# A change to a kernel

A Trainium2 kernel in Tile for eight cores. Each change is traced through the code before it is run; then its result is given, and at the end why.

## The inputs

From the reference program:

~~~python
kernel_name = 'mk_cond_seq_d1_seqx_r4_31f89e'
~~~

The reference program's inputs, by name, type and shape, before any split over the cores:

~~~text
x: bfloat16 [8, 512, 256]
cond_2048: bfloat16 [8, 512]
mask_BxSx1_fk1: bfloat16 [8, 512, 1]
L0_cond_ln_w: bfloat16 [256]
L0_cond_ln_b: bfloat16 [256]
L0_cond_Wq: bfloat16 [256, 256]
L0_cond_bq: bfloat16 [256]
L0_cond_Wk: bfloat16 [256, 256]
L0_cond_bk: bfloat16 [256]
L0_cond_Wv: bfloat16 [256, 256]
L0_cond_bv: bfloat16 [256]
L0_cond_W_emb: bfloat16 [512, 512]
L0_cond_b_emb: bfloat16 [512]
L0_cond_ln2_w: bfloat16 [256]
L0_cond_ln2_b: bfloat16 [256]
L0_cond_W_out: bfloat16 [256, 256]
L0_cond_b_out: bfloat16 [256]
~~~

## The kernel

This version passes the check below.

~~~python
from concourse import mybir, bass
from concourse.replica_groups import get_cc_xor_peer_info
BF = mybir.dt.bfloat16
F32 = mybir.dt.float32
I32 = mybir.dt.int32
ALU = mybir.AluOpType
ACTF = mybir.ActivationFunctionType
AX = mybir.AxisListType
ENG = mybir.EngineType
EPS = 1e-5
def input_shard_spec():
    b = ("core_a", "core_b", "hbm")
    return {
        "x": (b, None, None),
        "cond_2048": (b, None),
        "mask_BxSx1_fk1": (b, None, None),
    }
def accumulate(nc, items, start=True, stop=True, reopen=False):
    for i, (o, l, r) in enumerate(items):
        nc.tensor.matmul(o, l, r, start=start and i == 0, stop=stop and i == len(items) - 1, skip_group_check=reopen)
ORDER = """
st_.V.0 st_.V.1 ag.V.0 ag.V.1 st_.V.3 mcp.P st_.V.2 pw.G.0 kmask.P.0 mc_.A ag.V.3 ag.V.2 kmask.P.1 xn_.V.1
pw.G.1 xn_.V.0 xT.P.1 xn_.V.3 vcp.P xT.P.0 xn_.V.2 vb.P.1 vc_.A xev.V.0.1 xev.A.0.0 xT.P.3 xT.P.2 vb.P.0
xev.A.1.0 xev.V.1.1 qb.P.0 vmm.P.0 ce_.A kmm.P.0.0 kmm.P.0.1 vmm.P.1 kmax.V.0 kmm.P.1.0 vev.A.1 kmm.P.1.1
qmm.P.0 G_.G.0 kmax.V.1 qb.P.1 kexp.A.0 qmm.P.1 vmm.P.2 cr_.V vev.V.0 vmm.P.3 kexp.A.1 G_.G.1 ktr.P.0 qred.V.1
qmm.P.2 vev.A.3 qred.V.0 ktr.P.1 vev.A.2 qmm.P.3 ekev.V.0 qsub.P.0 ekev.A.1 qsub.P.1 qred.V.2 vcp2.P attmm.P.0
qexp.A.1 qred.V.3 attmm.P.1 qexp.A.0 vc2_.V qtr.P.1 arec.V.0 qsub.P.3 vc2p.G arec.V.1 ep.P aev.V.0 eqev.A.1
aev.V.1 qexp.A.3 qtr.P.0 em_.V ymm.P.1 eqev.A.0 qtr.P.3 dA_.V.0 dA_.G.1 qsub.P.2 yrec.V.1 Bt.G eqev.A.3 ymm.P.0
ymul.V.1 abc.P Bb_.G qexp.A.2 opre.P.3 yrec.V.0 dB_.G.0 abcev.A ysq.V.1 dB_.G.1 qtr.P.2 load.A opre.P.0 ymean.V.1
ymul.V.0 bpre.P.1 pwy.G.1 ymm.P.3 z_.V.1 bpre.P.0 d.G.1 opre.P.1 ysq.V.0 yTr.P.1 yrec.V.3 ymean.V.0 sil.A.1
ymul.V.3 pwy.G.0 eqev.A.2 z_.V.0 om.P.1 d.G.0 ymm.P.2 ysq.V.3 oev.A.1 yTr.P.0 bpre.P.3 yrec.V.2 opre.P.2
ymean.V.3 sil.A.0 ymul.V.2 pwy.G.3 z_.V.3 om.P.0 d.G.3 bpre.P.2 ysq.V.2 oev.A.0 yTr.P.3 ymean.V.2 sil.A.3 z_.V.2
pwy.G.2 om.P.3 d.V.2 oev.A.3 yTr.P.2 sil.A.2 om.P.2 oev.A.2
"""
def kernel(tc, ins, outs):
    nc = tc.nc
    out = outs[0]
    P = "L0_cond_"
    x = ins["x"]
    V, A, T, G, S = nc.vector, nc.scalar, nc.tensor, nc.gpsimd, nc.sync
    with tc.sbuf_pool(name="sb", bufs=1) as sb, tc.tile_pool(
        name="ps", bufs=1, space=bass.MemoryType.PSUM
    ) as ps:
        def tile(shape, dt, name):
            return sb.tile(shape, dt, name=name)
        tiles = {}
        def bank(name, b, shape, dt=F32):
            if name not in tiles:
                tiles[name] = ps.tile(shape, dt, tag=f"b{b}", name=name)
            return tiles[name]
        recv = [tile([128, 8, 256], BF, f"recv{t}") for t in range(4)]
        ot = [tile([128, 256], BF, f"ot{t}") for t in range(4)]
        with tc.manual_schedule(engines={ENG.PE, ENG.DVE, ENG.Activation, ENG.SP, ENG.Pool}):
            xs = [tile([128, 256], BF, "x0"), tile([128, 256], BF, "x1"), tile([128, 2, 256], BF, "x23")]
            xv = x[0].rearrange("(t p) d -> p t d", p=128)
            S.dma_start(out=xs[0][:], in_=xv[:, 0])
            S.dma_start(out=xs[1][:], in_=xv[:, 1])
            S.dma_start(out=xs[2][:], in_=xv[:, 2:4])
            X = [xs[0][:], xs[1][:], xs[2][:, 0], xs[2][:, 1]]
            vr = tile([8, 128], BF, "vr")
            vr2 = tile([8, 128], BF, "vr2")
            def rows(t, r0, name, n, eng):
                src = ins[name] if name.startswith(P) else ins[name][0]
                eng.dma_start(out=t[r0 : r0 + n, :], in_=src.rearrange("(c p) -> c p", p=128))
            def wload(name, n=2, w=256):
                t = tile([128, n, w], BF, name)
                S.dma_start(out=t[:], in_=ins[P + name].rearrange("(c p) d -> p c d", p=128))
                return t
            def bload(name):
                t = tile([128, 256], BF, name + "_b")
                S.dma_start(out=t[:], in_=ins[P + name].rearrange("(o d) -> o d", o=1).broadcast_to([128, 256]))
                return t
            wz = tile([128, 256], BF, "wz")
            mb = tile([128, 512], BF, "mb")
            V.memset(wz[:], 0.0)
            V.memset(mb[32:64, :], 1.0)
            V.memset(mb[64:128, :], 1.0)
            S.dma_start(out=mb[0:32, :], in_=ins["mask_BxSx1_fk1"][0].rearrange("t o -> o t").broadcast_to([32, 512]))
            Wk = wload("Wk")
            bvb = bload("bv")
            bqb = bload("bq")
            Wv = wload("Wv")
            Wq = wload("Wq")
            We = wload("W_emb", 4, 512)
            Wo = wload("W_out")
            bob = bload("b_out")
            pid = S.partition_id()
            A.preload_act_table_set("exp_and_others")
            rows(vr, 0, P + "ln_w", 2, G)
            rows(vr, 2, P + "ln_b", 2, G)
            rows(vr, 4, "cond_2048", 4, G)
            ident = tile([128, 128], BF, "ident")
            G.memset(ident[:], 0.0)
            G.affine_select(out=ident[:], in_=ident[:], compare_op=ALU.not_equal, fill=1.0,
                            base=0, pattern=[[-1, 128]], channel_multiplier=1)
            row0 = tile([128, 128], BF, "row0")
            V.memset(row0[:], 0.0)
            V.memset(row0[0:1, :], 1.0)
            mrow = tile([128, 128], BF, "mrow")
            V.memset(mrow[:], 0.0)
            V.memset(mrow[0:1, :], 1.0e6)
            V.memset(mrow[32:33, :], -1.0e6)
            mhalf = tile([128, 2], F32, "mhalf")
            V.memset(mhalf[:], -0.5)
            ones = tile([128, 128], BF, "ones")
            V.memset(ones[:], 1.0)
            vs = tile([128, 4, 2, 130], BF, "vs")
            V.memset(vs[:, :, :, 128:130], 1.0)
            bmask = tile([128, 128], BF, "bmask")
            att = [tile([128, 132], BF, f"att{c}") for c in range(2)]
            def late_consts():
                rows(vr2, 0, P + "b_emb", 4, G)
                rows(vr2, 4, P + "ln2_w", 2, G)
                rows(vr2, 6, P + "ln2_b", 2, G)
                G.memset(bmask[:], 0.0)
                for h in range(4):
                    G.memset(bmask[32 * h : 32 * h + 32, 32 * h : 32 * h + 32], 1.0)
                for c in range(2):
                    G.memset(att[c][:, 128:132], 0.0)
                    for h in range(4):
                        G.memset(att[c][32 * h : 32 * h + 32, 128 + h : 129 + h], 1.0)
            wp = bank("wp", 6, [128, 256])
            for i in range(14):
                T.matmul(wp[:], wz[:, 0:128], wz[:], start=True, stop=True)
            mc = tile([128, 4], F32, "mc")
            st = [tile([128, 6], F32, f"st{t}") for t in range(4)]
            mv = [tile([128, 2, 2], F32, f"mv{h}") for h in range(2)]
            rs = [tile([128, 2], F32, f"rs{h}") for h in range(2)]
            xn = [tile([128, 256], BF, f"xn{t}") for t in range(4)]
            vc = tile([128, 8], F32, "vc")
            xnT = [[tile([128, 256], BF, f"xnT{h}{c}") for c in range(2)] for h in range(2)]
            ce = tile([128, 4], F32, "ce")
            cr = tile([128, 4], F32, "cr")
            cs = tile([128, 4], BF, "cs")
            em = tile([128, 4], F32, "em")
            Bb = tile([128, 2], F32, "Bb")
            dA = [tile([128, 128], BF, f"dA{c}") for c in range(2)]
            dB = [tile([128, 128], BF, f"dB{c}") for c in range(2)]
            Abc = tile([128, 256], BF, "Abc")
            vc2 = tile([128, 8], F32, "vc2")
            nk = [tile([128, 1], F32, f"nk{c}") for c in range(2)]
            rk = [tile([128, 1], F32, f"rk{c}") for c in range(2)]
            ekT = [tile([128, 512], BF, f"ekT{c}") for c in range(2)]
            ek = [tile([128, 4, 128], BF, f"ek{c}") for c in range(2)]
            mq = [tile([128, 8], BF, f"mq{t}") for t in range(4)]
            eqn = [tile([128, 256], BF, f"eqn{t}") for t in range(4)]
            eqT = [tile([128, 2, 128], BF, f"eqT{t}") for t in range(4)]
            rq = [tile([128, 2, 4], F32, f"rq{t}") for t in range(4)]
            y = [tile([128, 2, 4, 32], BF, f"y{t}") for t in range(4)]
            sty = [tile([128, 6], F32, f"sty{t}") for t in range(4)]
            mvy = [tile([128, 2], F32, f"mvy{t}") for t in range(4)]
            r2 = [tile([128, 1], F32, f"r2{t}") for t in range(4)]
            z = [tile([128, 256], BF, f"z{t}") for t in range(4)]
            dg = [tile([128, 128], BF, f"dg{t}") for t in range(4)]
            hT = [tile([128, 2, 128], BF, f"hT{t}") for t in range(4)]
            def kT(c):
                return bank(f"kT{c}", c, [128, 512])
            def xp(h, c):
                return bank(f"xp{h}{c}", 2 + h if c else 6 + h, [128, 256], BF)
            def vp(h):
                return bank(f"vp{h}", 4 + h, [128, 2, 256])
            def qp(h):
                return bank(f"qp{h}", 2 + h, [128, 2, 256])
            def ekp(c):
                return bank(f"ekp{c}", 6 + c, [128, 4, 128], BF)
            def eqp(t):
                return bank(f"eqp{t}", 4 + t % 2, [128, 2, 128], BF)
            def ap(c):
                return bank(f"ap{c}", c, [128, 129])
            def yp(t):
                return bank(f"yp{t}", t % 2, [128, 2, 132])
            def yT(t):
                return bank(f"yT{t}", 6 + t % 2, [128, 2, 128])
            def opt(t):
                return bank(f"op{t}", (2, 3, 4, 5)[t], [128, 256])
            def lx(t, f):
                return xnT[t // 2][f][:, 128 * (t % 2) : 128 * (t % 2) + 128]
            def yf(t):
                return y[t][:].rearrange("p c h d -> p (c h d)")
            def diag(e, o, col):
                if e == "A":
                    A.activation(o[:], ident[:], ACTF.Copy, scale=col)
                else:
                    (G if e == "G" else V).tensor_scalar(o[:], ident[:], col, None, ALU.mult)
            S2 = {}
            def step(f):
                S2[f.__name__] = f
            @step
            def st_(e, t):
                V.bn_stats(st[t][:], X[t])
            @step
            def ag(e, t):
                V.bn_aggr(mv[t // 2][:, t % 2], st[t][:])
            @step
            def pw(e, h):
                G.tensor_scalar(rs[h][:], mv[h][:, :, 1], EPS, None, ALU.add)
                G.tensor_tensor(rs[h][:], rs[h][:], mhalf[:], ALU.pow)
                if h == 1:
                    late_consts()
            @step
            def xn_(e, t):
                V.tensor_scalar(xn[t][:], X[t], mv[t // 2][:, t % 2, 0:1], rs[t // 2][:, t % 2 : t % 2 + 1], ALU.subtract, ALU.mult)
            @step
            def mcp(e):
                p = bank("mcp", 6, [128, 4])
                accumulate(nc, [(p[:, t : t + 1], mb[:, 128 * t : 128 * t + 128], row0[:, 0:1]) for t in range(4)])
            @step
            def mc_(e):
                A.copy(mc[:], tiles["mcp"][:])
            @step
            def kmask(e, c):
                accumulate(nc, [(kT(c)[:], mrow[:], mb[:])], stop=False)
            @step
            def vcp(e):
                T.transpose(bank("vcp", 7, [128, 8], BF)[:], vr[:], ident[0:8, 0:8])
            @step
            def vc_(e):
                (A.copy if e == "A" else V.tensor_copy)(vc[:], tiles["vcp"][:])
            @step
            def xT(e, t):
                for c in range(2):
                    T.transpose(xp(t // 2, c)[:, 128 * (t % 2) : 128 * (t % 2) + 128], xn[t][:, 128 * c : 128 * c + 128], ident[:])
            @step
            def xev(e, h, c):
                if e == "A":
                    A.activation(xnT[h][c][:], xp(h, c)[:], ACTF.Identity, bias=vc[:, 2 + c : 3 + c], scale=vc[:, c : c + 1])
                else:
                    V.tensor_scalar(xnT[h][c][:], xp(h, c)[:], vc[:, c : c + 1], vc[:, 2 + c : 3 + c], ALU.mult, ALU.add)
            @step
            def vb(e, h):
                accumulate(nc, [(vp(h)[:, j], row0[:], bvb[:]) for j in range(2)], stop=False)
            @step
            def qb(e, h):
                accumulate(nc, [(qp(h)[:, j], row0[:], bqb[:]) for j in range(2)], stop=False)
            @step
            def kmm(e, c, h):
                accumulate(nc, [(kT(c)[:, 256 * h : 256 * h + 256], Wk[:, f, 128 * c : 128 * c + 128], xnT[h][f][:])
                                for f in range(2)], start=False, stop=h == 1)
            @step
            def vmm(e, t):
                accumulate(nc, [(vp(t // 2)[:, t % 2], lx(t, f), Wv[:, f]) for f in range(2)], start=False, stop=t % 2 == 1)
            @step
            def qmm(e, t):
                accumulate(nc, [(qp(t // 2)[:, t % 2], lx(t, f), Wq[:, f]) for f in range(2)], start=False, stop=t % 2 == 1)
            @step
            def vev(e, t):
                o, i = vs[:, t, :, 0:128], vp(t // 2)[:, t % 2].rearrange("p (c l) -> p c l", c=2)
                if e == "A":
                    A.activation(o, i, ACTF.Copy, scale=mc[:, t : t + 1])
                else:
                    V.tensor_scalar(o, i, mc[:, t : t + 1], None, ALU.mult)
            @step
            def kmax(e, c):
                V.tensor_reduce(nk[c][:], kT(c)[:], AX.X, ALU.max, negate=True)
            @step
            def kexp(e, c):
                A.activation(ekT[c][:], kT(c)[:], ACTF.Exp, bias=nk[c][:])
            @step
            def ktr(e, c):
                for t in range(4):
                    T.transpose(ekp(c)[:, t], ekT[c][:, 128 * t : 128 * t + 128], ident[:])
            @step
            def ekev(e, c):
                (A.copy if e == "A" else V.tensor_copy)(ek[c][:], ekp(c)[:])
            @step
            def attmm(e, c):
                for t in range(4):
                    T.matmul(ap(c)[:], ek[c][:, t], vs[:, t, c, 0:129], start=t == 0, stop=t == 3)
            @step
            def arec(e, c):
                V.reciprocal(rk[c][:], ap(c)[:, 128:129])
            @step
            def aev(e, c):
                V.scalar_tensor_tensor(att[c][:, 0:128], ap(c)[:, 0:128], rk[c][:], bmask[:], ALU.mult, ALU.mult)
            @step
            def qred(e, t):
                V.tensor_reduce(mq[t][:], qp(t // 2)[:, t % 2].rearrange("p (h d) -> p h d", d=32), AX.X, ALU.max, negate=True)
            @step
            def qsub(e, t):
                T.matmul(qp(t // 2)[:, t % 2].rearrange("p (h d) -> p h d", d=32), ident[:],
                         mq[t][:].unsqueeze(2).to_broadcast([128, 8, 32]), start=False, stop=True, skip_group_check=True)
            @step
            def qexp(e, t):
                A.activation(eqn[t][:], qp(t // 2)[:, t % 2], ACTF.Exp)
            @step
            def qtr(e, t):
                for c in range(2):
                    T.transpose(eqp(t)[:, c], eqn[t][:, 128 * c : 128 * c + 128], ident[:])
            @step
            def eqev(e, t):
                (A.copy if e == "A" else V.tensor_copy)(eqT[t][:], eqp(t)[:])
            @step
            def ymm(e, t):
                accumulate(nc, [(yp(t)[:, c], eqT[t][:, c], att[c][:]) for c in range(2)])
            @step
            def yrec(e, t):
                V.reciprocal(rq[t][:], yp(t)[:, :, 128:132])
            @step
            def ymul(e, t):
                V.tensor_tensor(y[t][:], yp(t)[:, :, 0:128].rearrange("p c (h d) -> p c h d", d=32),
                                rq[t][:].unsqueeze(3).to_broadcast([128, 2, 4, 32]), ALU.mult)
            @step
            def ysq(e, t):
                V.bn_stats(sty[t][:], yf(t))
            @step
            def ymean(e, t):
                V.bn_aggr(mvy[t][:], sty[t][:])
            @step
            def pwy(e, t):
                G.tensor_scalar(r2[t][:], mvy[t][:, 1:2], EPS, None, ALU.add)
                G.tensor_tensor(r2[t][:], r2[t][:], mhalf[:, 0:1], ALU.pow)
            @step
            def z_(e, t):
                (G if e == "G" else V).scalar_tensor_tensor(z[t][:], yf(t), mvy[t][:, 0:1], Abc[:], ALU.subtract, ALU.mult)
            @step
            def d(e, t):
                diag(e, dg[t], r2[t][:])
            @step
            def bpre(e, t):
                accumulate(nc, [(yT(t)[:, c], dB[c][:], ones[:]) for c in range(2)], stop=False)
            @step
            def yTr(e, t):
                accumulate(nc, [(yT(t)[:, c], z[t][:, 128 * c : 128 * c + 128], dg[t][:]) for c in range(2)], start=False)
            @step
            def opre(e, t):
                accumulate(nc, [(opt(t)[:], ident[:], X[t]), (opt(t)[:], row0[:], bob[:])], stop=False)
            @step
            def sil(e, t):
                A.activation(hT[t][:], yT(t)[:], ACTF.Silu)
            @step
            def om(e, t):
                accumulate(nc, [(opt(t)[:], hT[t][:, c], Wo[:, c]) for c in range(2)], start=False)
            @step
            def oev(e, t):
                (A.copy if e == "A" else V.tensor_copy)(ot[t][:], opt(t)[:])
            @step
            def load(e):
                A.preload_act_table(ACTF.Silu)
            @step
            def ce_(e):
                A.activation(ce[:], vc[:, 4:8], ACTF.Exp, scale=-1.0)
            @step
            def cr_(e):
                V.reciprocal(cr[:], ce[:])
            @step
            def vcp2(e):
                T.transpose(bank("vcp2", 6, [128, 8], BF)[:], vr2[:], ident[0:8, 0:8])
            @step
            def vc2_(e):
                V.tensor_copy(vc2[:], tiles["vcp2"][:])
            @step
            def ep(e):
                p = bank("ep", 7, [128, 4])
                accumulate(nc, [(p[:, j : j + 1], We[:, f, 128 * j : 128 * j + 128], cs[:, f : f + 1])
                                for j in range(4) for f in range(4)])
            @step
            def vc2p(e):
                G.tensor_scalar(vc2[:, 0:2], vc2[:, 0:2], 1.0, None, ALU.add)
            @step
            def em_(e):
                V.tensor_tensor(em[:], tiles["ep"][:], vc2[:, 0:4], ALU.add)
            @step
            def G_(e, i):
                if i == 0:
                    G.tensor_scalar(ce[:], ce[:], 1.0, None, ALU.add)
                else:
                    G.tensor_tensor(cs[:], vc[:, 4:8], cr[:], ALU.mult)
            @step
            def dA_(e, c):
                (G if e == "G" else V).tensor_scalar(dA[c][:], ident[:], em[:, c : c + 1], vc2[:, 4 + c : 5 + c], ALU.mult, ALU.mult)
            @step
            def abc(e):
                p = bank("abc", 7, [128, 256])
                accumulate(nc, [(p[:, 128 * c : 128 * c + 128], ones[:], dA[c][:]) for c in range(2)])
            @step
            def abcev(e):
                (A.copy if e == "A" else V.tensor_copy)(Abc[:], tiles["abc"][:])
            @step
            def Bt(e):
                (G if e == "G" else V).tensor_tensor(Bb[:], em[:, 0:2], vc2[:, 6:8], ALU.mult)
            @step
            def Bb_(e):
                (G if e == "G" else V).tensor_tensor(Bb[:], Bb[:], em[:, 2:4], ALU.add)
            @step
            def dB_(e, c):
                diag(e, dB[c], Bb[:, c : c + 1])
            for item in ORDER.split():
                nm, eng, *args = item.split(".")
                S2[nm](eng, *map(int, args))
        groups = ((1, 4), (4, 8))
        with tc.collective(
            replica_groups=[list(range(8))], shared_outs=[r[:] for r in recv], sems=8
        ) as cc:
            for arm in tc.SwitchCoreId([mybir.EngineType.Pool], n=128):
                rank = arm.logical % 8
                if rank == 0:
                    cc.wait_entry_barrier(synchronizes=[r[:] for r in recv])
                    for t in (1, 0, 3, 2):
                        for g, (lo, hi) in enumerate(groups):
                            tot = sum(
                                bin(get_cc_xor_peer_info(arm.logical, r, node_id_4=arm.node_id_4).peer_dma_mask).count("1")
                                for r in range(lo, hi)
                            )
                            cc.wait_inc(cc.sems[2 * t + g], tot, acquire=[recv[t][:, lo:hi]])
                else:
                    info = get_cc_xor_peer_info(arm.logical, rank, node_id_4=arm.node_id_4)
                    g = 0 if rank < 4 else 1
                    for t in (1, 0, 3, 2):
                        cc.remote_dma(recv[t][:, rank, :], ot[t][:], remote_sem=cc.sems[2 * t + g], pid=info.peer_pid,
                                      routing_id=info.peer_routing_id, dma_engine_mask=info.peer_dma_mask)
        with tc.If(pid == 0):
            for t in (1, 0, 3, 2):
                ov = out[:, 128 * t : 128 * t + 128, :].rearrange("b p d -> p b d")
                S.dma_start(out=ov[:, 0], in_=ot[t][:])
                for lo, hi in groups:
                    S.dma_start(out=ov[:, lo:hi], in_=recv[t][:, lo:hi])
~~~

## The check

Each version is built for the chip and then run in the instruction-level simulator with its race detector on. The run must end, and the outputs must be finite and agree with the reference within bounds. A version can fail by a data race, a semaphore race, a deadlock, NaN or inf, wrong values, a read of memory that it has not written, or a refusal by the build. The simulator fills memory that was never written with NaN and refuses most reads of bytes that still belong to an earlier tile. Tile gives a tile its slot at its first write; tiles of one tag take their slots in the order in which the code first writes them, while other ready work may be reordered; a deadlock over slots is found when the kernel is built. The race detector takes semaphore waits and drains, with what follows from them, as order. Queue order serves between TensorE's matmuls and transposes, except in the row-tile case below; on another engine it does not order a compute instruction's write after an earlier compute instruction's read, whatever the distance. It also counts as data races, when nothing orders them, two engines on one PSUM bank and 32-partition quadrant, reads included; two matmuls from different row tiles of one tiling mode into one bank and quadrant; and two Pool instructions in which different Q7 cores both read or both write the same 16 partitions, the cores being counted from each operand's start partition. A wait on an engine's compute instruction covers its earlier compute instructions. Most reads of SBUF or PSUM bytes last written under another tensor's name are refused, padding included.

## Change 1, to the kernel above

~~~diff
--- before.py
+++ after.py
@@ -19,18 +19,19 @@
     for i, (o, l, r) in enumerate(items):
         nc.tensor.matmul(o, l, r, start=start and i == 0, stop=stop and i == len(items) - 1, skip_group_check=reopen)
 ORDER = """
-st_.V.0 st_.V.1 ag.V.0 ag.V.1 st_.V.3 mcp.P st_.V.2 pw.G.0 kmask.P.0 mc_.A ag.V.3 ag.V.2 kmask.P.1 xn_.V.1
-pw.G.1 xn_.V.0 xT.P.1 xn_.V.3 vcp.P xT.P.0 xn_.V.2 vb.P.1 vc_.A xev.V.0.1 xev.A.0.0 xT.P.3 xT.P.2 vb.P.0
-xev.A.1.0 xev.V.1.1 qb.P.0 vmm.P.0 ce_.A kmm.P.0.0 kmm.P.0.1 vmm.P.1 kmax.V.0 kmm.P.1.0 vev.A.1 kmm.P.1.1
-qmm.P.0 G_.G.0 kmax.V.1 qb.P.1 kexp.A.0 qmm.P.1 vmm.P.2 cr_.V vev.V.0 vmm.P.3 kexp.A.1 G_.G.1 ktr.P.0 qred.V.1
-qmm.P.2 vev.A.3 qred.V.0 ktr.P.1 vev.A.2 qmm.P.3 ekev.V.0 qsub.P.0 ekev.A.1 qsub.P.1 qred.V.2 vcp2.P attmm.P.0
-qexp.A.1 qred.V.3 attmm.P.1 qexp.A.0 vc2_.V qtr.P.1 arec.V.0 qsub.P.3 vc2p.G arec.V.1 ep.P aev.V.0 eqev.A.1
-aev.V.1 qexp.A.3 qtr.P.0 em_.V ymm.P.1 eqev.A.0 qtr.P.3 dA_.V.0 dA_.G.1 qsub.P.2 yrec.V.1 Bt.G eqev.A.3 ymm.P.0
-ymul.V.1 abc.P Bb_.G qexp.A.2 opre.P.3 yrec.V.0 dB_.G.0 abcev.A ysq.V.1 dB_.G.1 qtr.P.2 load.A opre.P.0 ymean.V.1
-ymul.V.0 bpre.P.1 pwy.G.1 ymm.P.3 z_.V.1 bpre.P.0 d.G.1 opre.P.1 ysq.V.0 yTr.P.1 yrec.V.3 ymean.V.0 sil.A.1
-ymul.V.3 pwy.G.0 eqev.A.2 z_.V.0 om.P.1 d.G.0 ymm.P.2 ysq.V.3 oev.A.1 yTr.P.0 bpre.P.3 yrec.V.2 opre.P.2
-ymean.V.3 sil.A.0 ymul.V.2 pwy.G.3 z_.V.3 om.P.0 d.G.3 bpre.P.2 ysq.V.2 oev.A.0 yTr.P.3 ymean.V.2 sil.A.3 z_.V.2
-pwy.G.2 om.P.3 d.V.2 oev.A.3 yTr.P.2 sil.A.2 om.P.2 oev.A.2
+st_.V.0 st_.V.1 ag.V.0 ag.V.1 st_.V.3 ln.A.0 mcp.P st_.V.2 kmask.P.0 ex.A.0 mc_.A ag.V.3 ag.V.2 kmask.P.1
+xn_.V.1 ln.A.1 xn_.V.0 vcp.P ex.A.1 xT.P.1 vb.P.0 vc_.A xn_.V.3 xT.P.0 xn_.V.2 vb.P.1 xev.A.0.0 xT.P.3
+xev.V.0.1 xT.P.2 qb.P.1 xev.V.1.1 qb.P.0 vmm.P.0 xev.V.1.0 vmm.P.1 kmm.P.0.0 vev.V.0 kmm.P.0.1 kmm.P.1.0
+kmax.V.0 kmm.P.1.1 vev.A.1 qmm.P.2 qmm.P.0 kmax.V.1 vcp2.P kexp.A.0 qmm.P.3 qmm.P.1 vc2_.V qred.V.3 vmm.P.2
+kexp.A.1 vc2p.G vmm.P.3 qred.V.1 ktr.P.0 ce_.A qred.V.0 vev.A.3 ktr.P.1 G_.G.0 ekev.V.0 qsub.P.3 vev.A.2
+qsub.P.0 qsub.P.1 ekev.V.1 qexp.A.3 attmm.P.0 cr_.V qexp.A.0 qred.V.2 attmm.P.1 G_.G.1 qexp.A.1 qtr.P.0
+arec.V.0 ep.P arec.V.1 aev.V.0 eqev.A.0 aev.V.1 qtr.P.1 qsub.P.2 em_.V eqev.A.1 ymm.P.0 dA_.V.0 Bt.G qexp.A.2
+dA_.G.1 yrec.V.0 ymm.P.1 Bb_.V ymul.V.0 qtr.P.2 dB_.A.1 abc.P yrec.V.1 opre.P.1 eqev.V.2 ysq.A.0 yu.G.0
+ymul.V.1 dB_.G.0 ymm.P.2 abcev.A opre.P.2 cv_.V.0 ymean.V.0 load.A ysq.V.1 pwy.G.0 opre.P.0 z_.V.0 qtr.P.3
+bpre.P.1 yu.G.1 bpre.P.0 d.V.0 ymean.G.1 yrec.V.2 cv_.G.1 eqev.V.3 yTr.P.0 pwy.G.1 ymul.V.2 ymm.P.3 sil.A.0
+z_.V.1 ysq.A.2 yu.G.2 om.P.0 ymean.G.2 d.V.1 yrec.V.3 cv_.V.2 oev.A.0 yTr.P.1 ymul.V.3 bpre.P.2 pwy.G.2
+sil.A.1 z_.V.2 ysq.A.3 yu.G.3 om.P.1 d.V.2 ymean.G.3 cv_.V.3 yTr.P.2 oev.A.1 z_.V.3 opre.P.3 pwy.G.3 sil.A.2
+bpre.P.3 om.P.2 d.V.3 yTr.P.3 oev.A.2 sil.A.3 om.P.3 oev.A.3
 """
 def kernel(tc, ins, outs):
     nc = tc.nc
@@ -57,8 +58,8 @@
             S.dma_start(out=xs[1][:], in_=xv[:, 1])
             S.dma_start(out=xs[2][:], in_=xv[:, 2:4])
             X = [xs[0][:], xs[1][:], xs[2][:, 0], xs[2][:, 1]]
-            vr = tile([8, 128], BF, "vr")
-            vr2 = tile([8, 128], BF, "vr2")
+            vr = tile([4, 128], BF, "vr")
+            vr2 = tile([12, 128], BF, "vr2")
             def rows(t, r0, name, n, eng):
                 src = ins[name] if name.startswith(P) else ins[name][0]
                 eng.dma_start(out=t[r0 : r0 + n, :], in_=src.rearrange("(c p) -> c p", p=128))
@@ -85,10 +86,9 @@
             Wo = wload("W_out")
             bob = bload("b_out")
             pid = S.partition_id()
-            A.preload_act_table_set("exp_and_others")
+            A.preload_act_table_set("natural_log_exp_and_others")
             rows(vr, 0, P + "ln_w", 2, G)
             rows(vr, 2, P + "ln_b", 2, G)
-            rows(vr, 4, "cond_2048", 4, G)
             ident = tile([128, 128], BF, "ident")
             G.memset(ident[:], 0.0)
             G.affine_select(out=ident[:], in_=ident[:], compare_op=ALU.not_equal, fill=1.0,
@@ -100,8 +100,10 @@
             V.memset(mrow[:], 0.0)
             V.memset(mrow[0:1, :], 1.0e6)
             V.memset(mrow[32:33, :], -1.0e6)
-            mhalf = tile([128, 2], F32, "mhalf")
+            mhalf = tile([128, 1], F32, "mhalf")
             V.memset(mhalf[:], -0.5)
+            epsc = tile([128, 1], F32, "epsc")
+            V.memset(epsc[:], EPS)
             ones = tile([128, 128], BF, "ones")
             V.memset(ones[:], 1.0)
             vs = tile([128, 4, 2, 130], BF, "vs")
@@ -109,6 +111,7 @@
             bmask = tile([128, 128], BF, "bmask")
             att = [tile([128, 132], BF, f"att{c}") for c in range(2)]
             def late_consts():
+                rows(vr2, 8, "cond_2048", 4, G)
                 rows(vr2, 0, P + "b_emb", 4, G)
                 rows(vr2, 4, P + "ln2_w", 2, G)
                 rows(vr2, 6, P + "ln2_b", 2, G)
@@ -119,15 +122,17 @@
                     G.memset(att[c][:, 128:132], 0.0)
                     for h in range(4):
                         G.memset(att[c][32 * h : 32 * h + 32, 128 + h : 129 + h], 1.0)
+            late_consts()
             wp = bank("wp", 6, [128, 256])
             for i in range(14):
                 T.matmul(wp[:], wz[:, 0:128], wz[:], start=True, stop=True)
             mc = tile([128, 4], F32, "mc")
             st = [tile([128, 6], F32, f"st{t}") for t in range(4)]
             mv = [tile([128, 2, 2], F32, f"mv{h}") for h in range(2)]
+            lnv = [tile([128, 2], F32, f"lnv{h}") for h in range(2)]
             rs = [tile([128, 2], F32, f"rs{h}") for h in range(2)]
             xn = [tile([128, 256], BF, f"xn{t}") for t in range(4)]
-            vc = tile([128, 8], F32, "vc")
+            vc = tile([128, 4], F32, "vc")
             xnT = [[tile([128, 256], BF, f"xnT{h}{c}") for c in range(2)] for h in range(2)]
             ce = tile([128, 4], F32, "ce")
             cr = tile([128, 4], F32, "cr")
@@ -137,7 +142,7 @@
             dA = [tile([128, 128], BF, f"dA{c}") for c in range(2)]
             dB = [tile([128, 128], BF, f"dB{c}") for c in range(2)]
             Abc = tile([128, 256], BF, "Abc")
-            vc2 = tile([128, 8], F32, "vc2")
+            vc2 = tile([128, 12], F32, "vc2")
             nk = [tile([128, 1], F32, f"nk{c}") for c in range(2)]
             rk = [tile([128, 1], F32, f"rk{c}") for c in range(2)]
             ekT = [tile([128, 512], BF, f"ekT{c}") for c in range(2)]
@@ -147,16 +152,18 @@
             eqT = [tile([128, 2, 128], BF, f"eqT{t}") for t in range(4)]
             rq = [tile([128, 2, 4], F32, f"rq{t}") for t in range(4)]
             y = [tile([128, 2, 4, 32], BF, f"y{t}") for t in range(4)]
-            sty = [tile([128, 6], F32, f"sty{t}") for t in range(4)]
-            mvy = [tile([128, 2], F32, f"mvy{t}") for t in range(4)]
-            r2 = [tile([128, 1], F32, f"r2{t}") for t in range(4)]
+            sqj = [tile([128, 256], BF, f"sqj{t}") for t in range(4)]
+            sy, my, uy, ssq, cv, r2 = ([tile([128, 1], F32, f"{n}{t}") for t in range(4)]
+                                       for n in ("sy", "my", "uy", "ssq", "cv", "r2"))
             z = [tile([128, 256], BF, f"z{t}") for t in range(4)]
             dg = [tile([128, 128], BF, f"dg{t}") for t in range(4)]
             hT = [tile([128, 2, 128], BF, f"hT{t}") for t in range(4)]
             def kT(c):
                 return bank(f"kT{c}", c, [128, 512])
             def xp(h, c):
-                return bank(f"xp{h}{c}", 2 + h if c else 6 + h, [128, 256], BF)
+                if h == 1:
+                    return bank("xp1", 7, [128, 2, 256], BF)[:, c]
+                return bank(f"xp0{c}", 2 if c else 6, [128, 256], BF)[:]
             def vp(h):
                 return bank(f"vp{h}", 4 + h, [128, 2, 256])
             def qp(h):
@@ -192,11 +199,11 @@
             def ag(e, t):
                 V.bn_aggr(mv[t // 2][:, t % 2], st[t][:])
             @step
-            def pw(e, h):
-                G.tensor_scalar(rs[h][:], mv[h][:, :, 1], EPS, None, ALU.add)
-                G.tensor_tensor(rs[h][:], rs[h][:], mhalf[:], ALU.pow)
-                if h == 1:
-                    late_consts()
+            def ln(e, h):
+                A.activation(lnv[h][:], mv[h][:, :, 1], ACTF.Ln, bias=epsc[:])
+            @step
+            def ex(e, h):
+                A.activation(rs[h][:], lnv[h][:], ACTF.Exp, scale=-0.5)
             @step
             def xn_(e, t):
                 V.tensor_scalar(xn[t][:], X[t], mv[t // 2][:, t % 2, 0:1], rs[t // 2][:, t % 2 : t % 2 + 1], ALU.subtract, ALU.mult)
@@ -212,7 +219,7 @@
                 accumulate(nc, [(kT(c)[:], mrow[:], mb[:])], stop=False)
             @step
             def vcp(e):
-                T.transpose(bank("vcp", 7, [128, 8], BF)[:], vr[:], ident[0:8, 0:8])
+                T.transpose(bank("vcp", 3, [128, 4], BF)[:], vr[:], ident[0:4, 0:4])
             @step
             def vc_(e):
                 (A.copy if e == "A" else V.tensor_copy)(vc[:], tiles["vcp"][:])
@@ -223,9 +230,9 @@
             @step
             def xev(e, h, c):
                 if e == "A":
-                    A.activation(xnT[h][c][:], xp(h, c)[:], ACTF.Identity, bias=vc[:, 2 + c : 3 + c], scale=vc[:, c : c + 1])
-                else:
-                    V.tensor_scalar(xnT[h][c][:], xp(h, c)[:], vc[:, c : c + 1], vc[:, 2 + c : 3 + c], ALU.mult, ALU.add)
+                    A.activation(xnT[h][c][:], xp(h, c), ACTF.Identity, bias=vc[:, 2 + c : 3 + c], scale=vc[:, c : c + 1])
+                else:
+                    V.tensor_scalar(xnT[h][c][:], xp(h, c), vc[:, c : c + 1], vc[:, 2 + c : 3 + c], ALU.mult, ALU.add)
             @step
             def vb(e, h):
                 accumulate(nc, [(vp(h)[:, j], row0[:], bvb[:]) for j in range(2)], stop=False)
@@ -297,21 +304,29 @@
                 V.reciprocal(rq[t][:], yp(t)[:, :, 128:132])
             @step
             def ymul(e, t):
-                V.tensor_tensor(y[t][:], yp(t)[:, :, 0:128].rearrange("p c (h d) -> p c h d", d=32),
-                                rq[t][:].unsqueeze(3).to_broadcast([128, 2, 4, 32]), ALU.mult)
+                V.scalar_tensor_tensor(y[t][:], yp(t)[:, :, 0:128].rearrange("p c (h d) -> p c h d", d=32), 1.0,
+                                       rq[t][:].unsqueeze(3).to_broadcast([128, 2, 4, 32]), ALU.mult, ALU.mult, accum_out=sy[t][:])
             @step
             def ysq(e, t):
-                V.bn_stats(sty[t][:], yf(t))
+                if e == "A":
+                    A.activation(sqj[t][:], yf(t), ACTF.Square, scale=1.0 / 16, accum_out=ssq[t][:])
+                else:
+                    V.scalar_tensor_tensor(sqj[t][:], yf(t), 1.0 / 256, yf(t), ALU.mult, ALU.mult, accum_out=ssq[t][:])
             @step
             def ymean(e, t):
-                V.bn_aggr(mvy[t][:], sty[t][:])
+                (G if e == "G" else V).tensor_scalar(my[t][:], sy[t][:], 1.0 / 256, None, ALU.mult)
+            @step
+            def yu(e, t):
+                (G if e == "G" else V).tensor_scalar(uy[t][:], sy[t][:], sy[t][:], 1.0 / 65536, ALU.mult, ALU.mult)
+            @step
+            def cv_(e, t):
+                (G if e == "G" else V).tensor_scalar(cv[t][:], ssq[t][:], uy[t][:], EPS, ALU.subtract, ALU.add)
             @step
             def pwy(e, t):
-                G.tensor_scalar(r2[t][:], mvy[t][:, 1:2], EPS, None, ALU.add)
-                G.tensor_tensor(r2[t][:], r2[t][:], mhalf[:, 0:1], ALU.pow)
+                G.tensor_tensor(r2[t][:], cv[t][:], mhalf[:], ALU.pow)
             @step
             def z_(e, t):
-                (G if e == "G" else V).scalar_tensor_tensor(z[t][:], yf(t), mvy[t][:, 0:1], Abc[:], ALU.subtract, ALU.mult)
+                (G if e == "G" else V).scalar_tensor_tensor(z[t][:], yf(t), my[t][:], Abc[:], ALU.subtract, ALU.mult)
             @step
             def d(e, t):
                 diag(e, dg[t], r2[t][:])
@@ -338,13 +353,13 @@
                 A.preload_act_table(ACTF.Silu)
             @step
             def ce_(e):
-                A.activation(ce[:], vc[:, 4:8], ACTF.Exp, scale=-1.0)
+                A.activation(ce[:], vc2[:, 8:12], ACTF.Exp, scale=-1.0)
             @step
             def cr_(e):
                 V.reciprocal(cr[:], ce[:])
             @step
             def vcp2(e):
-                T.transpose(bank("vcp2", 6, [128, 8], BF)[:], vr2[:], ident[0:8, 0:8])
+                T.transpose(bank("vcp2", 7, [128, 12], BF)[:], vr2[:], ident[0:12, 0:12])
             @step
             def vc2_(e):
                 V.tensor_copy(vc2[:], tiles["vcp2"][:])
@@ -364,7 +379,7 @@
                 if i == 0:
                     G.tensor_scalar(ce[:], ce[:], 1.0, None, ALU.add)
                 else:
-                    G.tensor_tensor(cs[:], vc[:, 4:8], cr[:], ALU.mult)
+                    G.tensor_tensor(cs[:], vc2[:, 8:12], cr[:], ALU.mult)
             @step
             def dA_(e, c):
                 (G if e == "G" else V).tensor_scalar(dA[c][:], ident[:], em[:, c : c + 1], vc2[:, 4 + c : 5 + c], ALU.mult, ALU.mult)
@@ -395,7 +410,7 @@
                 rank = arm.logical % 8
                 if rank == 0:
                     cc.wait_entry_barrier(synchronizes=[r[:] for r in recv])
-                    for t in (1, 0, 3, 2):
+                    for t in (0, 1, 2, 3):
                         for g, (lo, hi) in enumerate(groups):
                             tot = sum(
                                 bin(get_cc_xor_peer_info(arm.logical, r, node_id_4=arm.node_id_4).peer_dma_mask).count("1")
@@ -405,11 +420,11 @@
                 else:
                     info = get_cc_xor_peer_info(arm.logical, rank, node_id_4=arm.node_id_4)
                     g = 0 if rank < 4 else 1
-                    for t in (1, 0, 3, 2):
+                    for t in (0, 1, 2, 3):
                         cc.remote_dma(recv[t][:, rank, :], ot[t][:], remote_sem=cc.sems[2 * t + g], pid=info.peer_pid,
                                       routing_id=info.peer_routing_id, dma_engine_mask=info.peer_dma_mask)
         with tc.If(pid == 0):
-            for t in (1, 0, 3, 2):
+            for t in (0, 1, 2, 3):
                 ov = out[:, 128 * t : 128 * t + 128, :].rearrange("b p d -> p b d")
                 S.dma_start(out=ov[:, 0], in_=ot[t][:])
                 for lo, hi in groups:
~~~

### Trace

Step 1. Hunks in order.
- ORDER is rewritten. `pw` goes, `ln`, `ex`, `yu`, `cv_` arrive, and chunks now finish 0,1,2,3.
- `vr` is [4,128] and `vr2` [12,128]; the cond rows move to `vr2` 8:12.
- The activation set becomes `natural_log_exp_and_others`.
- `mhalf` is [128,1] and `epsc` is new.
- `late_consts()` runs before the warm-up matmuls.
- `lnv`, `sqj`, `sy/my/uy/ssq/cv/r2` are new; `vc` is 4 wide, `vc2` 12.
- `xp(1,c)` shares one tile in bank 7; `xp(0,c)` stays in 6 and 2.
- `vcp` moves to bank 3, `vcp2` to bank 7.
- The y statistics use accumulator outputs instead of bn_stats.
- `ce_` and `G_` read `vc2[:, 8:12]`.
- Send, wait and store loops run 0..3.

Step 2. Are all rows written before the two transposes? `vr` gets ln_w in 0:2 and ln_b in 2:4, which is all four. `vr2` gets b_emb 0:4, ln2_w 4:6, ln2_b 6:8, cond 8:12, which is all twelve. The identities are `ident[0:4, 0:4]` and `ident[0:12, 0:12]`; outputs are [128,4] and [128,12], even counts from a 4-byte boundary. The PSUM page's word-pair rule for 2-byte transposes is met.

Step 3. Does every bank change tenant after its last reader? With bufs=1, an inverted pair could deadlock.
- Bank 6: wp, mcp (read by `mc_.A`), xp00 from `xT.P.1` (read by `xev.A.0.0`), ekp0 (`ktr.P.0`, `ekev.V.0`), yT0 (`bpre.P.0` to `sil.A.0`), yT2 (`bpre.P.2`, after sil 0).
- Bank 7: xp1 from `xT.P.3`, last read `xev.V.1.0`; vcp2, read by `vc2_.V`; ekp1, `ktr.P.1` to `ekev.V.1`; ep to `em_.V`; abc to `abcev.A`; yT1, `bpre.P.1` to `sil.A.1`; yT3, `bpre.P.3` after that.
- Bank 3: vcp read by `vc_.A`, then `qb.P.1`; last qp1 read `qexp.A.2`, then `opre.P.1`.
- Bank 2: xp01 read by `xev.V.0.1`, then `qb.P.0`; `qexp.A.1`, then `opre.P.0`.
- Bank 4: vp0 ends at `vev.A.1`; eqp0 `qtr.P.0`/`eqev.A.0`; eqp2 `qtr.P.2`/`eqev.V.2`; then `opre.P.2`.
- Bank 5: vp1 ends at `vev.A.2`; eqp1; eqp3 `qtr.P.3`/`eqev.V.3`; then `opre.P.3`.
- Banks 0 and 1: `kexp` precedes `attmm`, `aev` precedes `ymm.0/1`, `ymul.V.0` precedes `ymm.P.2`, `ymul.V.1` precedes `ymm.P.3`.
Every change follows the last listed reader, so no slot cycle shows.

Step 4. Are producers ahead of consumers? `ag.V.0 ag.V.1` precede `ln.A.0`; `ag.V.3 ag.V.2` precede `ln.A.1`; `ex.A.1` precedes `xn_.V.3`. `vc_.A` precedes every `xev`. Both halves of xp1 are filled by `xT.P.3` and `xT.P.2` before `xev.V.1.1`. All four `xev` stand before `kmm.P.0.0`. Cond runs `vc2_.V`, `ce_.A`, `G_.G.0`, `cr_.V`, `G_.G.1`, `ep.P`. `vc2p.G` and `ep.P` precede `em_.V`; em then feeds dA, Bt, Bb and dB. No name is missing from the list.

Step 5. Do accumulation groups survive the order? `qb.P.1` opens qp1: j=0 clears the bank, j=1 overwrites on clear bits. Then qmm 2 and 3 add, `qred.V.3` and `qsub.P.3` follow, and later `qred.V.2`, `qsub.P.2`. None of these later matmuls starts a group, so no bits are cleared. In qp0 the order is qmm 0, 1, then the subtractions. vp0 has vmm 0, 1 before `vev.V.0`; vp1 has vmm 2, 3 before `vev.A.3`. The partial sums hold.

Step 6. The tail, trip t=0: `ymul.V.0` writes sy; `ysq.A.0` and `yu.G.0` follow; `cv_.V.0`, `ymean.V.0`, `pwy.G.0`, `z_.V.0`, `d.V.0`, `yTr.P.0`, with `abcev.A` before z. t=1: `ysq.V.1`, `yu.G.1`, `ymean.G.1`, `cv_.G.1`, `pwy.G.1`, then z, d. t=3: `ymul.V.3`, `ysq.A.3`, `yu.G.3`, `ymean.G.3`, `cv_.V.3`, `z_.V.3`, `pwy.G.3`, `bpre.P.3`, `d.V.3`, `yTr.P.3`. Each operand has its writer earlier.

Step 7. Is the arithmetic right? ssq is the sum of (y/16)² or y·y/256, the mean square. uy is sy²/65536, the squared mean. cv is ssq − uy + EPS, and `pow` −0.5 gives the inverse deviation; z subtracts sy/256. EPS is added once. The sums are in fp32, and bf16 rounding of y in ssq is unbiased. The first norm uses exp(−0.5·ln(var+EPS)), the same quantity. Cancellation would matter only if the mean dwarfed the spread, which averaged values over 256 channels do not suggest.

Step 8. Can `ymul` be encoded as `scalar_tensor_tensor`? It has one PSUM tensor input, as the PSUM page allows. The scalar-operand page of the Trainium skill says the three 3-D layout holds no immediate, and here an immediate 1.0 joins three [128,2,4,32] views. Merged separately, the output is one run of 256, the input is 2 by 128 at step 132, and the reciprocal is 8 by 32 with inner step 0. Each needs at most two free dims. The layout of this instruction and whether the builder merges views are not printed. This stays a build risk, as does the reduction operator behind `accum_out`, which by use must be a sum.

Step 9. Pool operands: `yu`, `cv_`, `ymean` and `pwy` touch only SBUF [128,1] tiles starting at partition 0. `late_consts()` moves unchanged behind the ident fill; its full and quarter memsets hit one tile, whose overlapping writes Tile orders. Later Pool work is on other bytes.

Step 10. Are the activation functions available? The ScalarE page puts exp and ln in the newly named set and says a load is inserted where a set lacks a function; Square after `load.A` is therefore covered at worst by a reload. `xp` now returns access patterns, and `xev` drops its `[:]` while `xT` slices them; both yield [128,256] or [128,128].

Step 11. Do the collective loops agree? Sender and waiter both index `cc.sems[2 * t + g]` with unchanged totals; only t's order moves, alike in all three loops. No wait loses its increment.

Step 12. No fault was followed to an end. The riskiest new access is the `ymul` form with its accumulator, closed only in part by the fact that each view merges to two dims. Of the memory moves, bank 7 is riskiest, closed by `xev.V.1.0` standing before `vcp2.P`. The forecast is a pass, with a build refusal as the main alternative.

Verdict before the run: it passes the check (chance of passing: 80 in 100).

### Result

The version passed the check.

## Why change 1 passed

A near version read memory that it had not written, or went out of bounds:

~~~text
concourse.bass_interp.WorkerFailure: Worker process crashed during simulation: 1 (exit code 1), 2 (exit code 1), 3 (exit code 1), 4 (exit code 1), 5 (exit code 1), 6 (exit code 1), 7 (exit code 1), 8 (exit code 1)
Worker 1 raised RuntimeError: Attempt to read data for sbuf tensor my0_269 (id: 106) accessed memory that's uninitialized
(The other workers' errors are in this exception's `raised`, and on stderr.)
~~~

From that version to this one:

~~~diff
--- before.py
+++ after.py
@@ -318,8 +318,8 @@
             @step
             def yu(e, t):
-                V.tensor_scalar(uy[t][:], sy[t][:], my[t][:], EPS, ALU.mult, ALU.subtract)
+                (G if e == "G" else V).tensor_scalar(uy[t][:], sy[t][:], sy[t][:], 1.0 / 65536, ALU.mult, ALU.mult)
             @step
             def cv_(e, t):
-                (G if e == "G" else V).tensor_tensor(cv[t][:], ssq[t][:], uy[t][:], ALU.subtract)
+                (G if e == "G" else V).tensor_scalar(cv[t][:], ssq[t][:], uy[t][:], EPS, ALU.subtract, ALU.add)
             @step
             def pwy(e, t):
~~~

The tightest place is the order of `yu` and `ymean`. ORDER runs them for chunk 0 as `yu.G.0`, then `cv_.V.0`, then `ymean.V.0`; chunks 1, 2 and 3 also put `yu` ahead of `ymean`. `ymean` is the only writer of `my[t]`. It is safe here because `yu` takes `sy[t][:]` twice: `sy[t][:], sy[t][:], 1.0 / 65536`. `sy` is written by the `accum_out=sy[t][:]` of `ymul`, which stands before `yu` for every chunk. `cv_` then needs only `ssq` and `uy`, and `my` is first read by `z_`, after `ymean`.

The near version's `yu` read `my[t][:]`, and the message names tensor `my0_269` as uninitialized. That is chunk 0's tile, read by `yu.G.0` before `ymean.V.0` filled it (the message does not name the instruction, but in that version only `yu` and `z_` read `my`, and `z_.V.0` stands after `ymean.V.0`). The rule comes from the check and the message: most reads of SBUF or PSUM need an earlier write in the code. Tile orders a read after earlier writers and cannot supply a later one.

The `EPS` now enters in `cv_` by `ALU.subtract, ALU.add`, once.

The trace in hindsight. Step 6 decided it: it lists `yu.G.0` ahead of `ymean.V.0` and finds each operand written earlier, though it never says that `yu` must avoid `my`. Step 9 is false where it says "`late_consts()` moves unchanged": it gains `rows(vr2, 8, "cond_2048", 4, G)`. It also says the memsets "hit one tile"; they hit three, `bmask` and two `att` tiles. Step 8 left the view merging and the accumulator's operator open, and step 12 ranked that form as the main risk; the build and the values settle both for this case, not for a chip. Steps 8 and 10 leaned on builder behaviour that is not printed. Step 1 is false where it counts `r2` among the new tiles: the version before the change already had `r2` as four [128,1] tiles.

To carry over. When a statistic is split into small steps placed by an explicit order list, check for each step that the writer of every operand stands earlier in that list, chunk by chunk.
